# A change to a kernel

A Trainium2 kernel in Tile for eight cores. Each change is traced through the code before it is run; then its result is given, and at the end why.

## The reference

~~~python
import numpy as np
import jax
import jax.numpy as jnp
def _softmax(x, axis=-1):
    return jax.nn.softmax(x, axis=axis)
def _gelu(x):
    return jax.nn.gelu(x, approximate=True)
def _silu(x):
    return jax.nn.silu(x)
def _sigmoid(x):
    return jax.nn.sigmoid(x)
def _layernorm(x, axis=-1, eps=1e-05):
    m = jnp.mean(x, axis=axis, keepdims=True)
    v = jnp.var(x, axis=axis, keepdims=True)
    return (x - m) / jnp.sqrt(v + eps)
def _scatter_add(tgt, idx, src, axis=0):
    return tgt.at[idx].add(src)
def _segment_sum(src, seg, n):
    return jax.ops.segment_sum(src, seg, n)
kernel_name = 'mk_cond_seq_d1_seqx_r2_d9c5c8'
def setup_float32(seed: int=0):
    np.random.seed(seed)
    _w = jnp.asarray
    def _rec_inputs():
        import jax
        import jax.numpy as jnp
        _rk = jax.random.key(0)
        x = 7.22e-05 + 1 * jax.random.normal(jax.random.fold_in(_rk, 1), (2, 2048, 512), jnp.float32)
        _lenS = 2048 - jax.random.randint(jax.random.fold_in(_rk, 7), (2,), 0, max(1, 2048 // 4) + 1, jnp.int32)
        _lenS2 = 2048 - jax.random.randint(jax.random.fold_in(_rk, 8), (2,), 0, max(1, 2048 // 4) + 1, jnp.int32)
        cond_1024 = 0.00782532 + 1.00527 * jax.random.normal(jax.random.fold_in(_rk, 11), (2, 512), jnp.float32)
        return (x, cond_1024)
    x, cond_1024 = _rec_inputs()
    def _L0_cond_setup():
        import jax, jax.numpy as jnp
        import numpy as np
        H = 512
        NH = 16
        DH = H // NH
        MLP = 4 * H
        EPS = 1e-05
        def _ln(x):
            m = jnp.mean(x, axis=-1, keepdims=True)
            v = jnp.mean((x - m) ** 2, axis=-1, keepdims=True)
            return (x - m) * jax.lax.rsqrt(v + EPS)
        def _modulate(x, shift, scale):
            return x * (1.0 + scale[:, None, :]) + shift[:, None, :]
        key = jax.random.key(0)
        ks = jax.random.split(key, 12)
        s = 1.0 / np.sqrt(H)
        inp = {'x': jax.random.normal(ks[0], (8, 512, H), jnp.float32), 'c': jax.random.normal(ks[1], (8, H), jnp.float32), 'Wc': jax.random.normal(ks[2], (H, 6 * H), jnp.float32) * s, 'bc': jnp.zeros((6 * H,), jnp.float32), 'Wq': jax.random.normal(ks[3], (H, H), jnp.float32) * s, 'bq': jnp.zeros((H,), jnp.float32), 'Wk': jax.random.normal(ks[4], (H, H), jnp.float32) * s, 'bk': jnp.zeros((H,), jnp.float32), 'Wv': jax.random.normal(ks[5], (H, H), jnp.float32) * s, 'bv': jnp.zeros((H,), jnp.float32), 'Wo': jax.random.normal(ks[6], (H, H), jnp.float32) * s, 'bo': jnp.zeros((H,), jnp.float32), 'W1': jax.random.normal(ks[7], (H, MLP), jnp.float32) * s, 'b1': jnp.zeros((MLP,), jnp.float32), 'W2': jax.random.normal(ks[8], (MLP, H), jnp.float32) * (1.0 / np.sqrt(MLP)), 'b2': jnp.zeros((H,), jnp.float32)}
        return inp
    _L0_cond_all = _L0_cond_setup()
    _L0_cond_in = {k: v for k, v in _L0_cond_all.items() if k in ('Wc', 'bc', 'Wq', 'bq', 'Wk', 'bk', 'Wv', 'bv', 'Wo', 'bo', 'W1', 'b1', 'W2', 'b2')}
    del _L0_cond_all
    return {'x': x, 'cond_1024': cond_1024, 'L0_cond_Wc': _L0_cond_in['Wc'], 'L0_cond_bc': _L0_cond_in['bc'], 'L0_cond_Wq': _L0_cond_in['Wq'], 'L0_cond_bq': _L0_cond_in['bq'], 'L0_cond_Wk': _L0_cond_in['Wk'], 'L0_cond_bk': _L0_cond_in['bk'], 'L0_cond_Wv': _L0_cond_in['Wv'], 'L0_cond_bv': _L0_cond_in['bv'], 'L0_cond_Wo': _L0_cond_in['Wo'], 'L0_cond_bo': _L0_cond_in['bo'], 'L0_cond_W1': _L0_cond_in['W1'], 'L0_cond_b1': _L0_cond_in['b1'], 'L0_cond_W2': _L0_cond_in['W2'], 'L0_cond_b2': _L0_cond_in['b2']}
def reference_float32(x, cond_1024, L0_cond_Wc, L0_cond_bc, L0_cond_Wq, L0_cond_bq, L0_cond_Wk, L0_cond_bk, L0_cond_Wv, L0_cond_bv, L0_cond_Wo, L0_cond_bo, L0_cond_W1, L0_cond_b1, L0_cond_W2, L0_cond_b2):
    import jax
    import jax.numpy as jnp
    def _L0_cond_ref(x, c, Wc, bc, Wq, bq, Wk, bk, Wv, bv, Wo, bo, W1, b1, W2, b2):
        import jax, jax.numpy as jnp
        import numpy as np
        H = 512
        NH = 16
        DH = H // NH
        MLP = 4 * H
        EPS = 1e-05
        def _ln(x):
            m = jnp.mean(x, axis=-1, keepdims=True)
            v = jnp.mean((x - m) ** 2, axis=-1, keepdims=True)
            return (x - m) * jax.lax.rsqrt(v + EPS)
        def _modulate(x, shift, scale):
            return x * (1.0 + scale[:, None, :]) + shift[:, None, :]
        B, S, _ = x.shape
        c6 = jax.nn.silu(c) @ Wc + bc
        sh_msa, sc_msa, g_msa, sh_mlp, sc_mlp, g_mlp = jnp.split(c6, 6, axis=-1)
        xm = _modulate(_ln(x), sh_msa, sc_msa)
        q = (xm @ Wq + bq).reshape(B, S, NH, DH)
        k = (xm @ Wk + bk).reshape(B, S, NH, DH)
        v = (xm @ Wv + bv).reshape(B, S, NH, DH)
        q = q / DH
        w = jnp.einsum('bqhc,bkhc->bhqk', q, k)
        w = jax.nn.softmax(w, axis=-1)
        y = jnp.einsum('bhqk,bkhc->bqhc', w, v).reshape(B, S, H)
        x = x + g_msa[:, None, :] * (y @ Wo + bo)
        xm2 = _modulate(_ln(x), sh_mlp, sc_mlp)
        h = jax.nn.gelu(xm2 @ W1 + b1, approximate=False)
        x = x + g_mlp[:, None, :] * (h @ W2 + b2)
        return x
    x = _L0_cond_ref(x, cond_1024, L0_cond_Wc, L0_cond_bc, L0_cond_Wq, L0_cond_bq, L0_cond_Wk, L0_cond_bk, L0_cond_Wv, L0_cond_bv, L0_cond_Wo, L0_cond_bo, L0_cond_W1, L0_cond_b1, L0_cond_W2, L0_cond_b2)
    return x
_drawn_inputs = setup_float32
def setup_float32(seed=0):
    import zlib
    import numpy as np
    out = dict(_drawn_inputs(seed))
    spreads = {'L0_cond_bc': (0.0, 0.1),
     'L0_cond_bq': (0.0, 0.8),
     'L0_cond_bk': (0.0, 0.8),
     'L0_cond_bv': (0.0, 0.1),
     'L0_cond_bo': (0.0, 0.1),
     'L0_cond_b1': (0.0, 0.1),
     'L0_cond_b2': (0.0, 0.1)}
    factors = {'L0_cond_Wq': 4.643, 'L0_cond_Wk': 4.55}
    for name, (base, spread) in spreads.items():
        noise = np.random.default_rng([zlib.crc32(name.encode()), seed]).standard_normal(out[name].shape)
        drawn = base * np.exp(spread * noise) if base else spread * noise
        out[name] = jnp.asarray(drawn.astype(out[name].dtype))
    for name, factor in factors.items():
        out[name] = (out[name] * factor).astype(out[name].dtype)
    return out
def setup_inputs():
    return {k: jnp.asarray(v).astype(jnp.bfloat16) for k, v in setup_float32(0).items()}
def reference(**inputs):
    out = reference_float32(**{k: v.astype(jnp.float32) for k, v in inputs.items()})
    return jax.tree.map(lambda v: v.astype(jnp.bfloat16), out)
~~~

## The kernel

This version passes the check below. Parts that the changes do not touch are left out, as marked.

~~~python
import contextlib
from concourse import bass, mybir
from concourse.libnrt import (
    TRN2_NUM_CORES_PER_NODE,
    PhysicalAddress,
    get_dma_mask_from_physical,
    logical_to_physical_core_id,
)
from concourse.kernels.custom_comms.operand import DstId, remote_transfer
BF = mybir.dt.bfloat16
F32 = mybir.dt.float32
ALU = mybir.AluOpType
AF = mybir.ActivationFunctionType
ET = mybir.EngineType
NODE = TRN2_NUM_CORES_PER_NODE
GROUPS = [list(range(8))]
S = 2048
H = 512
EPS = 1e-5
LMIN = 1e-26
LMAX = 1e30
BQ = [512, 512, 512, 256, 256]
SL = [0, 1, 2, 3, 3]
RO = [0, 0, 0, 0, 64]
BR = [n // 4 for n in BQ]
NQB = 5
NCH = 4
PLAIN = (0, 1, 2, 3, 4, 5, 8, 12, 13)
PSUM = bass.MemoryType.PSUM
def input_shard_spec():
    return {}
def _phys(arm, rank):
    node_id_4 = arm.node_id_4
    lg = arm.logical % NODE
    return logical_to_physical_core_id(lg - lg % 8 + rank, node_id_4 & 1, trn_type="TRN2")
def _pick(ps, pd, taken, n):
    free = get_dma_mask_from_physical(ps, pd) & ~taken
    mine = [e for e in range(16) if free >> e & 1][:n]
    assert len(mine) == n, (ps, pd, hex(free))
    return sum(1 << e for e in mine)
def kernel(tc, ins, outs):
    nc = tc.nc
    out = outs[0]
    ins = {k: v[(slice(None),) * len(v.shape)] for k, v in ins.items()}
    x = ins["x"].rearrange("b s f -> (b s) f")
    Wc, bc = ins["L0_cond_Wc"], ins["L0_cond_bc"]
# ... lines 47 to 54 left out
    with es:
# ... lines 56 to 58 left out
        cst = es.enter_context(tc.tile_pool(name="cst", bufs=1))
        sm = es.enter_context(tc.tile_pool(name="sm", bufs=6))
        pp = es.enter_context(tc.tile_pool(name="pp", bufs=6))
        yp = es.enter_context(tc.tile_pool(name="yp", bufs=2))
        ps_s = es.enter_context(tc.tile_pool(name="ps_s", bufs=3, space=PSUM))
        ps_a = es.enter_context(tc.tile_pool(name="ps_a", bufs=1, space=PSUM))
        ps_m = es.enter_context(tc.tile_pool(name="ps_m", bufs=1, space=PSUM))
        early = contextlib.ExitStack()
        def T(shape, dt, name):
            return cst.tile(shape, dt, name=name)
        def mm(o, l, r, a, z, **kw):
            nc.tensor.matmul(o, l, r, start=a, stop=z, **kw)
        def bank(shape, dt):
            return ps_m.tile(shape, dt, name="ps")
# ... lines 73 to 75 left out
        qS = [T([128, 512], BF, f"qS{c}") for c in range(NCH)]
        va = [T([128, 4, 4, 33], BF, f"va{c}") for c in range(NCH)]
        xnT = [T([128, 4, 512], BF, f"xnT{c}") for c in range(NCH)]
        wcgf = T([128, 16 * H], BF, "wcg")
        wcg = wcgf[:].rearrange("p (k n) -> p k n", k=4)
        wo = T([128, 4, H], BF, "wo")
        w1 = T([128, 4, 2048], BF, "w1")
        w2 = T([128, 16, H], BF, "w2")
        b1T = T([128, 16], BF, "b1T")
        bcT = T([128, 24], BF, "bcT")
# ... lines 86 to 91 left out
        RL = T([128, 2 * NQB, 4, 2, 1], F32, "RL")
# ... lines 93 to 100 left out
        xs = early.enter_context(tc.tile_pool(name="xs", bufs=16))
        ea = early.enter_context(tc.tile_pool(name="ea", bufs=1))
        xw = early.enter_context(tc.tile_pool(name="xw", bufs=4))
        wca = ea.tile([128, 4, 1024], BF, name="wca")
        wqkv = [ea.tile([128, 4, 128], BF, name=f"w{n}") for n in "qkv"]
# ... lines 106 to 112 left out
        def load_x(t):
            xt[t] = xs.tile([128, H], BF, name="xx")
            nc.sync.dma_start(out=xt[t][:], in_=x[bass.ds(bat * S + t * 128, 128), :])
        def load_w(i, W):
            nc.sync.dma_start(out=wqkv[i][:], in_=W.rearrange("(k p) n -> p k n", p=128)[:, :, bass.ds(grp * 128, 128)])
# ... lines 118 to 141 left out
        wps = [ps_a.tile([128, 512], F32, name="acc")]
        def warmup(n):
            ps = wps[0]
            for _ in range(n):
                mm(ps[:], warm[:, 0:128], warm[:], True, True)
        c6T = T([128, 24], F32, "c6T")
        def cond_cols(j0, j1, w, wo_):
            ps = bank([128, 512], F32)
            for j in range(j0, j1):
                for k in range(4):
                    mm(ps[:, j - j0:j - j0 + 1], w[:, k, j * 128 - wo_:(j + 1) * 128 - wo_], sT[:, k:k + 1], k == 0, k == 3)
            nc.vector.tensor_add(c6T[:, j0:j1], ps[:, 0:j1 - j0], bcT[:, j0:j1])
        def stats(src, mv, ro=slice(0, 128)):
            st = sm.tile([128, 6], F32, name="st")
            nc.vector.bn_stats(st[ro], src)
            nc.vector.bn_aggr(mv, st[ro])
        def rstd(mv, rs, n, ro=slice(0, 128)):
            ve = sm.tile([128, 4], F32, name="ve")
            nc.vector.tensor_scalar_add(ve[ro, 0:n], mv, EPS)
            nc.gpsimd.tensor_tensor(rs, ve[ro, 0:n], mhalf[ro, 0:n], op=ALU.pow)
        xnt = {}
        lnp = {}
        def ln_stats(p, i=None):
            if i != 1:
                lnp[p] = sm.tile([128, 4, 2], F32, name="mv"), sm.tile([128, 4], F32, name="rs")
            mv, rs = lnp[p]
            for t in range(2) if i is None else (i,):
                stats(xt[2 * p + t][:], mv[:, t])
            if i != 0:
                rstd(mv[:, 0:2, 1], rs[:, 0:2], 2)
        def ln_norm(p, e1):
            mv, rs = lnp[p]
            for i, eng in ((0, nc.vector), (1, e1)):
                xnt[2 * p + i] = xw.tile([128, H], BF, name="xn")
                eng.tensor_scalar(xnt[2 * p + i][:], xt[2 * p + i][:], mv[:, i, 0:1], rs[:, i:i + 1],
                                  op0=ALU.subtract, op1=ALU.mult)
        def transposes(pt, t0):
            for i in range(2):
                for k in range(4):
                    nc.tensor.transpose(pt[:, k, i * 128:(i + 1) * 128], xnt[t0 + i][:, k * 128:(k + 1) * 128], ident[:])
        nc.vector.memset(warm[:], 0.0)
        warmup(16)
        mv0 = sm.tile([128, 4, 2], F32, name="mv")
        rs0 = sm.tile([128, 4], F32, name="rs")
# ... lines 186 to 192 left out
        def silu_c():
            nc.scalar.activation(ec[:], cT[:], AF.Exp, scale=-1.0)
            nc.vector.tensor_scalar_add(ec[:], ec[:], 1.0)
            nc.vector.reciprocal(rc[:], ec[:])
            nc.vector.tensor_mul(sT[:], rc[:], cT[:])
        silu_c()
        stats(xt[2][:], mv0[:, 2])
        ln_norm(0, nc.vector)
        stats(xt[3][:], mv0[:, 3])
        rstd(mv0[:, 2:4, 1], rs0[:, 2:4], 2)
        lnp[1] = mv0[:, 2:4], rs0[:, 2:4]
        pt0 = ps_s.tile([128, 2, 4, 256], BF, name="sp")
# ... lines 205 to 210 left out
        nc.vector.tensor_copy(shb[:], c6T[:, 0:4])
        ln_norm(1, nc.vector)
        warmup(3)
        transposes(pt0[:, 1], 2)
        psb = bank([128, 512], F32)
        for i in (1, 0, 2):
            for k in range(4):
                mm(psb[:, i:i + 1], wqkv[i][:, k], shb[:, k:k + 1], k == 0, k == 3)
        cqkv = T([128, 3], F32, "cqkv")
        for k in range(4):
            nc.scalar.activation(wmq[:, k, 0:128], wqkv[0][:, k], AF.Copy, scale=sc1[:, k:k + 1])
        for k in range(4):
            nc.vector.tensor_scalar_mul(wmk[:, k, 0:128], wqkv[1][:, k], sc1[:, k:k + 1])
# ... lines 224 to 227 left out
        def proj(ps, w, o, c):
            for k in range(4):
                mm(ps, w[:, k, o:o + 128], xnT[c][:, k], k == 0, k == 3)
        warmup(2)
        pkk = ps_s.tile([128, 2, 512], F32, name="sp")
        pkq = ps_s.tile([128, 2, 512], F32, name="sp")
        proj(pkk[:, 0], wmk, 0, 0)
        proj(pkq[:, 0], wmq, 0, 0)
        ln_stats(2, 0)
        nc.vector.tensor_scalar_add(kT[0][:], pkk[:, 0], cqkv[:, 1:2])
        ln_stats(2, 1)
        nc.scalar.activation(qT[0][:], pkq[:, 0], AF.Identity, bias=cqkv[:, 0:1])
        ln_norm(2, nc.vector)
        ln_stats(3)
        half = {}
        def v_proj(c, hf):
            if hf == 0:
                half["v"] = bank([128, 4, 128], F32)
            ps = half["v"]
            for t in range(2 * hf, 2 * hf + 2):
                for k in range(4):
                    mm(ps[:, t], xnT[c][:, k, t * 128:(t + 1) * 128], wmv[:, k], k == 0, k == 3)
            if hf:
                nc.vector.tensor_copy(va[c][:, :, :, 0:32], ps[:].rearrange("p t (h d) -> p t h d", h=4))
        def chunk_T(c, h):
            if c == 1 and h == 1:
                pt = ps_a.tile([128, 4, 256], BF, name="acc")
            else:
                pt = bank([128, 4, 256], BF)
            transposes(pt, c * 4 + 2 * h)
            nc.vector.tensor_copy(xnT[c][:, :, h * 256:(h + 1) * 256], pt[:])
        def dup(dst, src):
            nc.sync.dma_start(out=dst[64:128, :], in_=src[0:64, :])
            nc.sync.dma_start(out=dst[0:64, :], in_=src[64:128, :])
        def chunk_P(w, dst, dS, i, c, hf):
            if hf == 0:
                half["p"] = bank([128, 512], F32)
            ps = half["p"]
            for k in range(2 * hf, 2 * hf + 2):
                mm(ps[:], w[:, k], xnT[c][:, k], k == 0, k == 3)
            if hf:
                nc.vector.tensor_scalar_add(dst[c][:], ps[:], cqkv[:, i:i + 1])
                dup(dS[c], dst[c])
        def chunk_K(c, hf):
            chunk_P(wmk, kT, kS, 1, c, hf)
            if hf:
                load_gates(c)
        def chunk_Q(c, hf):
            chunk_P(wmq, qT, qS, 0, c, hf)
        segs = [(0, [0]), (0, [1]), (1, [0]), (0, [2]), (1, [1]), (0, [3]), (1, [2, 3])]
        segs += [(q, [0, 1, 2, 3]) for q in range(2, NQB)]
        seq = []
        for q, cs in segs:
# ... lines 281 to 284 left out
        NIT = len(seq)
# ... lines 286 to 290 left out
        def qk_mm(tiles, q, pr, kt, plain):
            n = BQ[q]
            nk = 512 // n
            def qcols(t, r):
                if n == 512:
                    return t[r:r + 32, :]
                return t[r:r + 32, :].rearrange("p (s u c) -> p u s c", u=2, c=64)[:, q - 3]
            for kk in range(nk):
                for odd in range(2):
                    k1 = kt + odd * nk + kk
                    own = (pr == 0) != bool(odd) or plain
                    base = pr * 64 if plain else odd * 64
                    k_, q_ = (kT, qT) if own else (kS, qS)
                    for h in range(2):
                        r = base + h * 32
                        mm(tiles[odd][:, h, kk * n:(kk + 1) * n], k_[k1 // 4][r:r + 32, (k1 % 4) * 128:(k1 % 4 + 1) * 128],
                           qcols(q_[SL[q]], r), True, True, tile_position=(r, 0))
        def emit_qk(j):
            q, pr, kt = seq[j][:3]
            tiles = [ps_s.tile([128, 2, 512], F32, name="sp") for _ in range(2)]
            qk_mm(tiles, q, pr, kt, j in PLAIN)
            slots[j] = tiles
        def emit_exp(j, i):
            p = pp.tile([128, 2, 512], BF, name="p")
            nc.scalar.activation(p[:], slots[j][i][:], AF.Exp, scale=1.0 / 32.0)
            ptl[j, i] = p
        def emit_pv(j):
# ... lines 318 to 320 left out
            if first:
                accs[0] = ps_a.tile([128, 512], F32, name="acc")
            acc = accs[0][:, 0:264].rearrange("p (s h d) -> p s h d", s=4, h=2)
            for i in range(2):
                p = ptl.pop((j, i))
                for kk in range(nk):
                    kt = kt0 + i * nk + kk
                    for h in range(2):
                        for s in range(ns):
                            mm(acc[:, s, h], p[:, h, (kk * ns + s) * 128:(kk * ns + s + 1) * 128], va[kt // 4][:, kt % 4, pr * 2 + h],
                               first and i == 0 and kk == 0 and h == 0 and s == 0, last and i == 1 and kk == nk - 1,
                               skip_group_check=True)
            if not last:
                return
            src = acc
            if not fin or cont:
                src = accS[q][pr]
                if cont:
                    nc.vector.tensor_add(src[:], acc, src[:])
                else:
                    nc.vector.tensor_copy(src[:], acc)
                if not fin:
                    return
            if q not in ys:
                ys[q] = yp.tile([128, 4, 4, 32], BF, name="y")
# ... lines 346 to 349 left out
        st = {}
        def y_T(q):
            ns = BQ[q] // 128
            if q == NQB - 1:
                pt = ps_s.tile([128, 2, 8, 128], BF, name="sp")[:, 0, 0:4]
            else:
                pt = bank([128, 4, 128], BF)
            for s in range(ns):
                nc.tensor.transpose(pt[:, s], ys[q][:, s].rearrange("p h d -> p (h d)"), ident[:])
            yT = yp.tile([128, 512], BF, name="yT")
            nc.vector.tensor_scalar_add(yT[:, 0:BQ[q]].rearrange("p (s f) -> p s f", f=128), pt[:, 0:ns], cqkv[:, 2:3])
            exchange(q, yT)
        def exchange(q, yT):
            tcc = st["cc"]
            arr = tcc.sems[q]
            R = BR[q]
# ... lines 366 to 378 left out
            tcc.wait_inc(arr, 16, acquire=[yall[:, SL[q], :, RO[q]:RO[q] + R]])
        def gather(q, ot, h0, n, sem):
            tcc = st["cc"]
            g = gath[q][h0 // 256] if n == 256 else gath[q]
            arr = tcc.sems[sem]
            inc = tcc.remote_dma_broadcast_einops(g[:], ot, remote_sem=arr, repeat="R p f -> S p R f")
            tcc.wait_inc(arr, inc, acquire=[g[:]])
            for b in range(2):
                nc.sync.dma_start(out=out[b, q * 512:q * 512 + 512, h0:h0 + n].rearrange("(s p) f -> p s f", p=128),
                                  in_=g[:, b * 4:b * 4 + 4])
        def mlp(q):
            d = st.setdefault("d34", {}) if q >= 3 else {}
            wk = st["wk"]
            R = BR[q]
            sl = SL[q]
            ro = slice(RO[q], RO[q] + R)
            al = slice(0, RO[q] + R)
            def wo_mm(i, ps=None):
                if i == 0:
                    d["wops"] = bank([128, 512], F32) if ps is None else ps
                ps = d["wops"]
                st["open"] = i == 0
                if q == 4 and i == 0:
                    mm(ps[al], ident[:], xo[:, sl], True, False)
                for g in range(2 * i, 2 * i + 2):
                    mm(ps[al], yall[:, sl, g, al], wo[:, g], g == 0 and q < 4, g == 3)
                if i == 0:
                    return
                if q < 3:
                    d["x1"] = wk.tile([128, H], F32, name="x1")
                elif q == 3:
                    d["x1"] = T([128, H], F32, "x1l")
                if q < 4:
                    x1 = d["x1"]
                    nc.vector.tensor_add(x1[ro], ps[ro], xo[ro, sl])
                else:
                    x1 = ps
                mv = sm.tile([128, 4, 2], F32, name="mv")
                rs = sm.tile([128, 4], F32, name="rs")
                stats(x1[ro], mv[ro, 0], ro)
                rstd(mv[ro, 0:1, 1], rs[ro, 0:1], 1, ro)
                d["mv"] = mv, rs
            def norm2():
                x1, (mv, rs) = d["x1"] if q < 4 else d["wops"], d["mv"]
                if q < 4:
                    d["xn"] = wk.tile([128, H], BF, name="xn2")
                xn = d["xn"]
                nc.vector.tensor_scalar(xn[ro], x1[ro], mv[ro, 0, 0:1], rs[ro, 0:1], op0=ALU.subtract, op1=ALU.mult)
            def add_b2():
                x1 = d["x1"]
                nc.vector.tensor_add(x1[ro], (x1 if q < 4 else d["wops"])[ro], gbias[ro, 1])
            d["add_b2"] = add_b2
            def tr():
                xn = d["xn"]
                if q == NQB - 1:
                    pts = [ps_s.tile([128, 2, 8, 128], BF, name="sp") for _ in range(2)]
                    pt = [pts[k % 2][:, 0, k // 2, al] for k in range(4)]
                else:
                    pt_ = bank([128, 4, 128], BF)
                    pt = [pt_[:, k, al] for k in range(4)]
                for k in range(4):
                    nc.tensor.transpose(pt[k], xn[al, k * 128:(k + 1) * 128], ident[al, al])
                if q == NQB - 1:
                    xm = d["xm"] = [wk.tile([128, 128], BF, name=f"xm{k}")[:, 0:R] for k in range(4)]
                else:
                    xm_ = wk.tile([128, 4, 128], BF, name="xm")
                    xm = d["xm"] = [xm_[:, k, 0:R] for k in range(4)]
                for k in range(4):
                    if q == NQB - 1 and k % 2:
                        nc.scalar.activation(xm[k], pt[k][:, ro], AF.Identity, scale=st["sc2"][:, k:k + 1], bias=c6T[:, 12 + k:13 + k])
                        continue
                    nc.vector.tensor_scalar(xm[k], pt[k][:, ro], st["sc2"][:, k:k + 1], c6T[:, 12 + k:13 + k], op0=ALU.mult, op1=ALU.add)
                if q < 4:
                    d["hb"] = wk.tile([128, 16, 128], F32, name="hb")
            def w1_mm(i, ph=None):
                m4 = i // 2
                if i % 2 == 0:
                    d["ph"] = bank([128, 4, 128], F32) if ph is None else ph.rearrange("p (m t) -> p m t", m=4)
                ph = d["ph"]
                st["open"] = i % 2 == 0
                for mmi in range(2 * (i % 2), 2 * (i % 2) + 2):
                    m = m4 * 4 + mmi
                    for k in range(4):
                        mm(ph[:, mmi, 0:R], w1[:, k, m * 128:(m + 1) * 128], d["xm"][k], k == 0, k == 3)
                if i % 2 == 0:
                    return
                nc.vector.tensor_tensor(d["hb"][:, m4 * 4:m4 * 4 + 4, ro], ph[:, :, 0:R],
                                        b1T[:, m4 * 4:m4 * 4 + 4].unsqueeze(2).broadcast_to([128, 4, R]), op=ALU.add)
            def gelu(a, z):
                if "hT" not in d:
                    d["hT"] = wk.tile([128, 16, 128], BF, name="hT")
                nc.scalar.activation(d["hT"][:, a:z, ro], d["hb"][:, a:z, ro], AF.Gelu)
            def w2_mm(i, n, po=None):
                if i == 0:
                    d["po"] = bank([128, 512], F32) if po is None else po
                st["open"] = i < n - 1
                for m in range(16 * i // n, 16 * (i + 1) // n):
                    mm(d["po"][:], d["hT"][:, m], w2[:, m], m == 0, m == 15)
                if i == n - 1:
                    ot = wk.tile([128, H], BF, name="ot")
                    nc.vector.tensor_add(ot[:], d["po"][:], d["x1"][:])
                    glist.append((q, ot[:]))
            def w2_tail(hf):
                c = slice(hf * 256, hf * 256 + 256)
                po = ps_s.tile([128, 2, 512], F32, name="sp")
                for m in range(16):
                    mm(po[:, 0, 0:256], d["hT"][:, m], w2[:, m, c], m == 0, m == 15)
                ot = wk.tile([128, 256], BF, name=f"ot{hf}")
                nc.vector.tensor_add(ot[:], po[:, 0, 0:256], d["x1"][:, c])
                gather(3, ot[:], hf * 256, 256, NQB + 3 + hf)
            st["w2_tail"] = w2_tail
            return wo_mm, tr, w1_mm, gelu, w2_mm, norm2, d["add_b2"]
        wl = {}
        out_rows = out[:, :, :].rearrange("b s f -> (b s) f")
        W1v = W1.rearrange("(k p) n -> p k n", p=128)
        W2v = W2.rearrange("(k p) n -> p k n", p=128)
        def load_gates(i):
            if i == 0:
                nc.sync.dma_start(out=wcg[:, :, 0:1024], in_=Wcv[:, :, 1024:2048])
            elif i == 1:
                nc.sync.dma_start(out=wcg[:, :, 1024:2048], in_=Wcv[:, :, 2048:3072])
                nc.sync.dma_start(out=bcT[:, 8:24], in_=bcv[:, 8:24])
                for i_, src in enumerate((bc[1024:1536], bc[2560:3072], bo, b2)):
                    nc.sync.dma_start(out=bcast[:, i_], in_=src.unsqueeze(0).broadcast_to([128, H]))
            elif i == 2:
                nc.sync.dma_start(out=wo[:], in_=Wo.rearrange("(k p) n -> p k n", p=128))
                nc.sync.dma_start(out=w1[:, :, 0:1024], in_=W1v[:, :, 0:1024])
            else:
                for q in range(4):
                    nc.sync.dma_start(out=xo[:, q], in_=x[bass.ds(bat * S + q * 512 + grp * 128, 128), :])
                nc.sync.dma_start(out=b1T[:], in_=b1.rearrange("(j p) -> p j", p=128))
                nc.sync.dma_start(out=w1[:, :, 1024:2048], in_=W1v[:, :, 1024:2048])
        def load_w2():
            for a in range(2):
                nc.sync.dma_start(out=w2[:, a * 8:a * 8 + 8], in_=W2v[:, a * 8:a * 8 + 8])
        gb = T([128, 2, H], BF, "gb")
        gbias = T([128, 2, H], BF, "gbias")
        sTb = T([128, 4, 128], BF, "sTb")
        nc.gpsimd.tensor_copy(sTb[:], sT[:].unsqueeze(2).broadcast_to([128, 4, 128]))
        def cond2():
            cond_cols(12, 20, wcg, 1024)
            sc2 = st["sc2"] = T([128, 4], F32, "sc2")
            nc.vector.tensor_scalar_add(sc2[:], c6T[:, 16:20], 1.0)
        def gate(i, hf):
            c0 = (0, 1536)[i]
            if hf == 0:
                half["g"] = bank([128, 512], F32)
            ps = half["g"]
            for k in range(2 * hf, 2 * hf + 2):
                mm(ps[:], sTb[:, k], wcg[:, k, c0:c0 + H], k == 0, k == 3)
            if hf == 0:
                return
            nc.vector.tensor_add(gb[:, i], ps[:], bcast[:, i])
            nc.vector.tensor_mul(gbias[:, i], gb[:, i], bcast[:, 2 + i])
        def scale_wo(k):
            nc.vector.tensor_mul(wo[:, k], wo[:, k], gb[:, 0])
        def add_xo(q):
            nc.vector.tensor_add(xo[:, q], xo[:, q], gbias[:, 0])
        def scale_w2(a):
            nc.vector.tensor_mul(w2[:, a], w2[:, a], gb[:, 1])
        forced = {}
        def at(it, fn, *a):
            forced.setdefault(it, []).append((fn, a))
        at(0, chunk_T, 1, 0)
        at(0, chunk_T, 1, 1)
        at(1, chunk_K, 1, 0)
        at(1, chunk_K, 1, 1)
        for it, fn, *a in ((2, v_proj, 1), (4, chunk_Q, 1), (6, chunk_T, 2), (8, chunk_K, 2), (10, v_proj, 2),
                           (12, chunk_T, 3), (14, chunk_K, 3), (16, v_proj, 3), (18, gate, 0), (20, gate, 1),
                           (22, chunk_Q, 2), (26, chunk_Q, 3)):
            at(it, fn, *a, 0)
            at(it + 1, fn, *a, 1)
        at(11, load_w2)
        at(25, y_T, 0)
        at(24, cond2)
        for k in range(4):
            at(20 + k, scale_wo, k)
        for q in range(4):
            at(21 + q, add_xo, q)
        for k in range(16):
            at(22 + k, scale_w2, k)
        pend = []
        def bg(start, gap, cost, fn, *a):
            pend.append((start, gap, cost, fn, a))
        def open_late():
            early.close()
            st["wk"] = es.enter_context(tc.tile_pool(name="wk", bufs=2))
            st["cc"] = es_m.enter_context(tc.collective(replica_groups=GROUPS, shared_outs=[yall[:], flg[:]] + [g[:] for g in gath[:-1] + gath[-1]], sems=2 * NQB + 2))
        ms = {}
        def add_mlp(q, start):
            def first():
                ms[q] = mlp(q)
                ms[q][0](0)
            bg(start, 1, 0.53, first)
            bg(0, 0, 0.53, lambda: ms[q][0](1))
            bg(0, 1, 0.0, lambda: ms[q][5]())
            bg(0, 1, 0.3, lambda: ms[q][1]())
            for m4 in range(8):
                if m4 == 6:
                    bg(0, 0, 0.0, lambda: ms[q][6]())
                bg(0, 1 if m4 == 0 else 0, 0.53 if q < 3 else 0.3, lambda m4=m4: ms[q][2](m4))
            def last():
                for q_ in (0, 1):
                    ms[q_][3](0, 8)
                    ms[q_][3](8, 16)
                for i in range(8):
                    ms[0][4](i, 8)
            if q == 1:
                bg(0, 1, 1.0, last)
                for i in range(8):
                    bg(0, 1 if i == 0 else 0, 0.53, lambda i=i: ms[1][4](i, 8))
        add_mlp(0, 28)
        add_mlp(1, 36)
        add_mlp(2, 51)
        add_mlp(3, 59)
        emit_qk(0)
        dup(kS[0], kT[0])
        dup(qS[0], qT[0])
        load_gates(0)
        v_proj(0, 0)
        v_proj(0, 1)
        ln_norm(3, nc.vector)
        after = {2: [(ln_stats, 4)], 3: [(ln_norm, 4), (ln_stats, 5)], 4: [(ln_norm, 5)],
                 6: [(ln_stats, 6)], 7: [(ln_norm, 6)], 10: [(ln_stats, 7)], 11: [(ln_norm, 7)]}
        glist = []
        def try_g(j):
            if glist and not (ylist and j >= min(ylist[0][0], 64) - 4):
                q, ot = glist.pop(0)
                gather(q, ot, 0, H, NQB + q)
        ylist = [(33, 1), (49, 2), (57, 3)]
        def try_y(j):
            if ylist and j >= ylist[0][0] and not st.get("open"):
                y_T(ylist.pop(0)[1])
                return 0.3
            return 0.0
        def check_range():
            rl = RL[:].rearrange("p a b c o -> p (a b c o)")
            n = 2 * NQB * 8
            g1 = T([128, n], F32, "g1")
            nc.vector.tensor_scalar(g1[:], rl, 1.0 / LMAX, None, op0=ALU.is_ge)
            g2 = T([128, n], F32, "g2")
            nc.vector.scalar_tensor_tensor(g2[:], rl, 1.0 / LMIN, g1[:], op0=ALU.is_le, op1=ALU.mult)
            g3 = sm.tile([128, 1], F32, name="g3")
            nc.vector.tensor_reduce(g3[:], g2[:], axis=mybir.AxisListType.X, op=ALU.add)
            st["g3"] = g3, n
        def check_send():
            g3, n = st["g3"]
            pf = st["pf"] = ps_s.tile([128, 2, 512], F32, name="sp")
            mm(pf[0:1, 0, 0:1], g3[:], onec[:], True, True)
        def check_bcast():
            pf = st["pf"]
            fs = T([1, 16], F32, "fs")
            nc.vector.tensor_copy(fs[:], pf[0:1, 0, 0:1].broadcast_to([1, 16]))
            tcc = st["cc"]
            arr = tcc.sems[2 * NQB + 1]
            inc = tcc.remote_dma_broadcast_einops(flg[:], fs[:], remote_sem=arr, repeat="R p f -> S p R f")
            tcc.wait_inc(arr, inc, acquire=[flg[:]])
        def check_read():
            n = st["g3"][1]
            tot = T([1, 1], F32, "tot")
            nc.vector.tensor_reduce(tot[:], flg[:, :, 0], axis=mybir.AxisListType.X, op=ALU.add)
            flag = st["flag"] = T([1, 1], mybir.dt.int32, "flag")
            nc.vector.tensor_scalar(flag[:], tot[:], 8.0 * 128 * n, None, op0=ALU.not_equal)
        def dummy(j, cols):
            while cols < (1150 if j > 24 else 700):
                mm(accs[0][:, 264:512], warm[:, 0:128], warm[:, 0:248], False, False, skip_group_check=True)
                cols += 248
        cols_of = {chunk_T: 1024, chunk_K: 1024, chunk_Q: 1024, v_proj: 1024, gate: 1024, y_T: 512}
        last_it = -10
        spent = 0.0
        def run_one(j):
            nonlocal last_it, spent
            _, _, cost, fn, a = pend.pop(0)
            fn(*a)
            last_it = j
            spent += cost
            return cost
        for j in range(NIT + 1):
            if j < NIT:
                emit_exp(j, 0)
            if j + 1 < NIT:
                emit_qk(j + 1)
            if j < NIT:
                emit_exp(j, 1)
            spent = max(spent - (1.05 if j < 58 else 1.5), -0.2)
            work = 0.0
            if st.get("open") and pend and pend[0][1] == 0 and spent < 0.35:
                work += run_one(j)
            fcols = sum(cols_of.get(fn, 0) for fn, _ in forced.get(j, ()))
            if 1 <= j < NIT and seq[j - 1][4]:
                ready = pend and j >= pend[0][0] and j - last_it >= pend[0][1] and spent < 0.35
                dummy(j - 1, fcols + (work + (pend[0][2] if ready else 0)) * 1930)
            if j >= 1:
                emit_pv(j - 1)
            for fn, a in forced.get(j, ()):
                fn(*a)
            for fn, p in after.get(j, ()):
                if fn is ln_norm:
                    fn(p, nc.gpsimd if p > 3 else nc.vector)
                else:
                    fn(p)
            if j == 24:
                open_late()
            try_g(j)
            y_ = try_y(j)
            work += y_
            spent += y_
            while pend and j >= pend[0][0] and j - last_it >= pend[0][1] and spent < 0.35:
                work += run_one(j)
                y_ = try_y(j)
                work += y_
                spent += y_
            if 0 < j < NIT and not seq[j - 1][4]:
                dummy(j - 1, fcols + work * 1930)
        y_T(NQB - 1)
        check_range()
        nc.scalar.activation(tiny[:], tiny[:], AF.Gelu)
        for i in range(4):
            ms[2][3](4 * i, 4 * i + 4)
        po2 = ps_a.tile([128, 512], F32, name="acc")
        for i in range(2):
            ms[2][4](i, 8, po2)
        for _, _, _, fn, a in pend:
            fn(*a)
        ms[3][3](0, 8)
        ms[3][3](8, 16)
        wo_mm, tr, w1_mm, gelu, w2_mm, norm2, add_b2 = mlp(NQB - 1)
        for i in range(2, 4):
            ms[2][4](i, 8)
        wo_mm(0)
        wo_mm(1)
        for i in range(4, 7):
            ms[2][4](i, 8)
        norm2()
        ms[2][4](7, 8)
        while glist:
            q, ot = glist.pop(0)
            gather(q, ot, 0, H, NQB + q)
        check_send()
        wps[0] = po2
        tr()
        add_b2()
        check_bcast()
        warmup(2)
        for m4 in range(4):
            ph = ps_s.tile([128, 2, 512], F32, name="sp")[:, 0]
            w1_mm(2 * m4, ph)
            w1_mm(2 * m4 + 1)
        for m4 in range(4):
            gelu(m4 * 4, m4 * 4 + 4)
        w2_tail = st["w2_tail"]
        w2_tail(0)
# ... lines 731 to 733 left out
        def slow_path():
            wk = st["wk"]
            X = mybir.AxisListType.X
# ... lines 737 to 741 left out
            nc.sync.dma_start(out=wo[:], in_=Wo.rearrange("(k p) n -> p k n", p=128))
            nc.sync.dma_start(out=w2[:], in_=W2v)
            cv = T([128, 4], F32, "cv")
            pbuf = xo[:, 0:4].rearrange("p a (b c) -> p (a b) c", c=128)
            pT = yall[:, 0:4].rearrange("p a b c -> p (a b) c")
            qt = T([128, 128], BF, "qt")
            with tc.For_i(0, 2, 1) as b:
# ... lines 749 to 756 left out
                for i, c0 in enumerate((0, 1536)):
                    ps = bank([128, 512], F32)
                    for k in range(4):
                        mm(ps[:], sTb[:, k], wcg[:, k, c0:c0 + H], k == 0, k == 3)
                    nc.vector.tensor_add(gb[:, i], ps[:], bcast[:, i])
                for c in range(NCH):
                    with tc.For_i(0, 4, 1) as t:
                        xx = wk.tile([128, H], BF, name="ot")
                        nc.sync.dma_start(out=xx[:], in_=x[bass.ds(b * S + c * 512 + t * 128, 128), :])
                        mv = sm.tile([128, 4, 2], F32, name="mv")
                        rs = sm.tile([128, 4], F32, name="rs")
                        stats(xx[:], mv[:, 0])
                        rstd(mv[:, 0:1, 1], rs[:, 0:1], 1)
                        xn = wk.tile([128, H], BF, name="xn2")
                        nc.vector.tensor_scalar(xn[:], xx[:], mv[:, 0, 0:1], rs[:, 0:1], op0=ALU.subtract, op1=ALU.mult)
                        pt = bank([128, 4, 128], BF)
                        for k in range(4):
                            nc.tensor.transpose(pt[:, k], xn[:, k * 128:(k + 1) * 128], ident[:])
                        nc.vector.tensor_copy(xnT[c][:, :, bass.ds(t * 128, 128)], pt[:])
                with tc.For_i(0, 4, 1) as g:
# ... lines 777 to 798 left out
                    for c in range(NCH):
                        with tc.For_i(0, 4, 1) as t:
                            nc.vector.tensor_copy(qt[:], qT[c][:, bass.ds(t * 128, 128)])
                            for h in range(4):
                                r = h * 32
                                sps = [ps_s.tile([128, 2, 512], F32, name="sp") for _ in range(2)]
# ... lines 805 to 807 left out
                                m2 = sm.tile([128, 4], F32, name="m2")
# ... lines 809 to 820 left out
                                acc = ps_a.tile([128, 512], F32, name="acc")
                                for kt in range(16):
                                    mm(acc[:, 0:33], pT[:, kt], va[kt // 4][:, kt % 4, h], kt == 0, kt == 15)
                                rl = sm.tile([128, 1], F32, name="rlf")
# ... lines 825 to 828 left out
                for hf in range(2):
                    with tc.For_i(0, 8, 1) as t:
                        xx = wk.tile([128, H], BF, name="ot")
                        nc.sync.dma_start(out=xx[:], in_=x[bass.ds(b * S + hf * 1024 + t * 128, 128), :])
                        yc = wk.tile([128, H], BF, name="xn2")
# ... lines 834 to 837 left out
                        xm = wk.tile([128, 4, 128], BF, name="xm")
# ... lines 839 to 843 left out
                        x1 = wk.tile([128, H], F32, name="x1")
# ... lines 845 to 847 left out
                        mv = sm.tile([128, 4, 2], F32, name="mv")
                        rs = sm.tile([128, 4], F32, name="rs")
                        stats(x1[:], mv[:, 0])
                        rstd(mv[:, 0:1, 1], rs[:, 0:1], 1)
                        xn = wk.tile([128, H], BF, name="xn2")
# ... lines 853 to 856 left out
                        xm = wk.tile([128, 4, 128], BF, name="xm")
# ... lines 858 to 860 left out
                        hb = wk.tile([128, 16, 128], F32, name="hb")
# ... lines 862 to 869 left out
                        hT = wk.tile([128, 16, 128], BF, name="hT")
# ... lines 871 to 874 left out
                        o1 = wk.tile([128, H], F32, name="x1")
                        nc.vector.tensor_add(o1[:], po[:], bcast[:, 3])
                        nc.vector.tensor_mul(o1[:], o1[:], gb[:, 1])
                        ot = wk.tile([128, H], BF, name="ot")
# ... lines 879 to 884 left out
~~~

## The check

Each version is built for the chip and then run in the instruction-level simulator with its race detector on. The run must end, and the outputs must be finite and agree with the reference within bounds. A version can fail by a data race, a semaphore race, a deadlock, NaN or inf, wrong values, a read of memory that it has not written, or a refusal by the build. The simulator fills memory that was never written with NaN and refuses most reads of bytes that still belong to an earlier tile. Tile gives a tile its slot at its first write; tiles of one tag take their slots in the order in which the code first writes them, while other ready work may be reordered; a deadlock over slots is found when the kernel is built.

## Change 1, to the kernel above

~~~diff
--- before.py
+++ after.py
@@ -25,7 +25,7 @@
 BR = [n // 4 for n in BQ]
 NQB = 5
 NCH = 4
-PLAIN = (0, 1, 2, 3, 4, 5, 8, 12, 13)
+PLAIN = (0, 1, 2, 3, 4, 5, 8, 9, 12, 13)
 PSUM = bass.MemoryType.PSUM
 def input_shard_spec():
     return {}
@@ -238,7 +238,6 @@
         ln_stats(2, 1)
         nc.scalar.activation(qT[0][:], pkq[:, 0], AF.Identity, bias=cqkv[:, 0:1])
         ln_norm(2, nc.vector)
-        ln_stats(3)
         half = {}
         def v_proj(c, hf):
             if hf == 0:
@@ -250,7 +249,7 @@
             if hf:
                 nc.vector.tensor_copy(va[c][:, :, :, 0:32], ps[:].rearrange("p t (h d) -> p t h d", h=4))
         def chunk_T(c, h):
-            if c == 1 and h == 1:
+            if False:
                 pt = ps_a.tile([128, 4, 256], BF, name="acc")
             else:
                 pt = bank([128, 4, 256], BF)
@@ -423,6 +422,11 @@
                 if q < 4:
                     d["xn"] = wk.tile([128, H], BF, name="xn2")
                 xn = d["xn"]
+                if q == 4:
+                    nb = sm.tile([128, 4], F32, name="ve")
+                    nc.vector.tensor_scalar(nb[ro, 0:1], mv[ro, 0, 0:1], rs[ro, 0:1], -1.0, op0=ALU.mult, op1=ALU.mult)
+                    nc.scalar.activation(xn[ro], x1[ro], AF.Identity, scale=rs[ro, 0:1], bias=nb[ro, 0:1])
+                    return
                 nc.vector.tensor_scalar(xn[ro], x1[ro], mv[ro, 0, 0:1], rs[ro, 0:1], op0=ALU.subtract, op1=ALU.mult)
             def add_b2():
                 x1 = d["x1"]
@@ -540,23 +544,25 @@
         def at(it, fn, *a):
             forced.setdefault(it, []).append((fn, a))
         at(0, chunk_T, 1, 0)
-        at(0, chunk_T, 1, 1)
-        at(1, chunk_K, 1, 0)
-        at(1, chunk_K, 1, 1)
-        for it, fn, *a in ((2, v_proj, 1), (4, chunk_Q, 1), (6, chunk_T, 2), (8, chunk_K, 2), (10, v_proj, 2),
-                           (12, chunk_T, 3), (14, chunk_K, 3), (16, v_proj, 3), (18, gate, 0), (20, gate, 1),
-                           (22, chunk_Q, 2), (26, chunk_Q, 3)):
+        at(0, ln_stats, 3, 1)
+        at(0, ln_norm, 3, nc.vector)
+        at(1, chunk_T, 1, 1)
+        at(2, chunk_K, 1, 0)
+        at(2, chunk_K, 1, 1)
+        for it, fn, *a in ((3, v_proj, 1), (5, chunk_Q, 1), (7, chunk_T, 2), (9, chunk_K, 2), (11, v_proj, 2),
+                           (13, chunk_T, 3), (15, chunk_K, 3), (17, v_proj, 3), (19, gate, 0), (21, gate, 1),
+                           (23, chunk_Q, 2), (27, chunk_Q, 3)):
             at(it, fn, *a, 0)
             at(it + 1, fn, *a, 1)
         at(11, load_w2)
-        at(25, y_T, 0)
-        at(24, cond2)
+        at(26, y_T, 0)
+        at(25, cond2)
         for k in range(4):
-            at(20 + k, scale_wo, k)
+            at(21 + k, scale_wo, k)
         for q in range(4):
-            at(21 + q, add_xo, q)
+            at(22 + q, add_xo, q)
         for k in range(16):
-            at(22 + k, scale_w2, k)
+            at(24 + k, scale_w2, k)
         pend = []
         def bg(start, gap, cost, fn, *a):
             pend.append((start, gap, cost, fn, a))
@@ -587,7 +593,7 @@
                 bg(0, 1, 1.0, last)
                 for i in range(8):
                     bg(0, 1 if i == 0 else 0, 0.53, lambda i=i: ms[1][4](i, 8))
-        add_mlp(0, 28)
+        add_mlp(0, 29)
         add_mlp(1, 36)
         add_mlp(2, 51)
         add_mlp(3, 59)
@@ -597,7 +603,7 @@
         load_gates(0)
         v_proj(0, 0)
         v_proj(0, 1)
-        ln_norm(3, nc.vector)
+        ln_stats(3, 0)
         after = {2: [(ln_stats, 4)], 3: [(ln_norm, 4), (ln_stats, 5)], 4: [(ln_norm, 5)],
                  6: [(ln_stats, 6)], 7: [(ln_norm, 6)], 10: [(ln_stats, 7)], 11: [(ln_norm, 7)]}
         glist = []
@@ -640,7 +646,7 @@
             flag = st["flag"] = T([1, 1], mybir.dt.int32, "flag")
             nc.vector.tensor_scalar(flag[:], tot[:], 8.0 * 128 * n, None, op0=ALU.not_equal)
         def dummy(j, cols):
-            while cols < (1150 if j > 24 else 700):
+            while cols < (1150 if j > 24 or j < 3 else 700):
                 mm(accs[0][:, 264:512], warm[:, 0:128], warm[:, 0:248], False, False, skip_group_check=True)
                 cols += 248
         cols_of = {chunk_T: 1024, chunk_K: 1024, chunk_Q: 1024, v_proj: 1024, gate: 1024, y_T: 512}
@@ -660,7 +666,7 @@
                 emit_qk(j + 1)
             if j < NIT:
                 emit_exp(j, 1)
-            spent = max(spent - (1.05 if j < 58 else 1.5), -0.2)
+            spent = max(spent - (1.05 if j < 58 else 2.0), -0.2)
             work = 0.0
             if st.get("open") and pend and pend[0][1] == 0 and spent < 0.35:
                 work += run_one(j)
@@ -677,7 +683,7 @@
                     fn(p, nc.gpsimd if p > 3 else nc.vector)
                 else:
                     fn(p)
-            if j == 24:
+            if j == 25:
                 open_late()
             try_g(j)
             y_ = try_y(j)
@@ -696,15 +702,9 @@
         for i in range(4):
             ms[2][3](4 * i, 4 * i + 4)
         po2 = ps_a.tile([128, 512], F32, name="acc")
-        for i in range(2):
+        wo_mm, tr, w1_mm, gelu, w2_mm, norm2, add_b2 = mlp(NQB - 1)
+        for i in range(4):
             ms[2][4](i, 8, po2)
-        for _, _, _, fn, a in pend:
-            fn(*a)
-        ms[3][3](0, 8)
-        ms[3][3](8, 16)
-        wo_mm, tr, w1_mm, gelu, w2_mm, norm2, add_b2 = mlp(NQB - 1)
-        for i in range(2, 4):
-            ms[2][4](i, 8)
         wo_mm(0)
         wo_mm(1)
         for i in range(4, 7):
@@ -718,6 +718,10 @@
         wps[0] = po2
         tr()
         add_b2()
+        for _, _, _, fn, a in pend:
+            fn(*a)
+        ms[3][3](0, 8)
+        ms[3][3](8, 16)
         check_bcast()
         warmup(2)
         for m4 in range(4):
~~~

### Trace

1. Hunks in order.
 - `PLAIN` gains 9: step 9 reads kT/qT instead of kS/qS.
 - `ln_stats(3)` leaves the prologue, to be split into halves.
 - `chunk_T(1,1)` takes a ps_m bank, not ps_a's "acc".
 - `norm2` for q=4 becomes a ScalarE Identity with a new `nb` (tag "ve").
 - The `at` table moves mostly one trip later; `scale_w2` two.
 - `add_mlp(0)` starts at 29.
 - `ln_stats(3,0)` replaces the early `ln_norm(3)`.
 - `dummy` pads to 1150 for j<3.
 - The budget after 58 is 2.0.
 - `open_late` is at 25.
 - In the tail, `mlp(4)` is made earlier, `w2_mm` 0..3 of q=2 run on po2 together, and the drain of `pend` plus q=3's gelus move behind q=4's `tr()` and `add_b2()`.

2. Step numbering. The body of the `seq` loop is left out. A 512-row block takes 2 key tiles per step and pair, so 4 steps per chunk: q0 c0 is 0-3, q0 c1 4-7, q1 c0 8-11, q0 c2 12-15, q1 c1 16-19, q0 c3 20-23, q1 c2,3 24-31, q2 32-47, q3 48-55, q4 56-63. This agrees with `ylist` 33, 49, 57 and with the constant 64, so NIT is 64.

3. Are K, V and Q still written before use? `emit_qk(j+1)` precedes the forced work of trip j. kT[1] is finished at trip 2, and qk(4) is issued in trip 3. va[1] finishes at 4, and pv(4) comes in trip 5. Q1 finishes at 6, qk(8) in 7. K2 finishes at 10, qk(12) in 11; v2 at 12, pv(12) in 13. K3 finishes at 16, qk(20) in 19; v3 at 18, pv(20) in 21. Q2 at 24 and Q3 at 28 are ahead of 32 and 48. Step 9 reads kT[0] and qT[1], both written.

4. Does the layernorm split leave a gap? `ln_stats(3,0)` creates `lnp[3]`; trip 0 calls `ln_stats(3,1)`, which runs rstd, then `ln_norm(3, nc.vector)`. `chunk_T(1,1)` in trip 1 reads xnt 6 and 7. For the four "xn" slots: pair 6 is written in `after[7]`, behind forced `chunk_T(2,0)`, which consumes pair 4. Pair 7 at 11 follows `chunk_T(2,1)` at 8. No slot cycle arises.

5. ps_m has one slot, so no other bank may open between two halves. Trips 3-4 v, 5-6 Q, 7, 8 T, 9-10 K, 11-12 v, 13, 14 T, 15-16 K, 17-18 v, 19-20 and 21-22 gates, 23-24 Q, 25 cond2, 26 y_T, 27-28 Q, 29 mlp(0). These do not interleave.

6. Weights: gb[:,0] is ready at 20 and `scale_wo` starts at 21; gb[:,1] at 22, `scale_w2` 24..39. The first `w2_mm` is in `last`, which step 8 places at 45. `open_late` at 25 precedes `y_T(0)` at 26, which needs `st["cc"]`. The extra dummy columns write acc 264:512, which the evacuation of 0:264 does not read.

7. New ScalarE op: PSUM rows 64:128 in, bf16 SBUF rows 64:128 out, scale and bias as [64,1] pointers. (x·rs) + (-mean·rs) is the same normalisation, and the Trainium skill's ScalarE page says identity sits in every table set. `nb` is written just before it. Legal.

8. The moved drain: what is left in `pend` when the loop ends, and does it share state with q=4? `d = st.setdefault("d34", {}) if q >= 3 else {}` gives q=3 and q=4 one dict. Budget by hand:
 - j=29: A, B (0.86). 30: norm2. 31: tr. 32: w1 0,1. 33: y_T(1), w1 2. 34: 3,4. 35: 5, add_b2, 6. 36: w1 7.
 - mlp(1): 37 A,B; 38; 39; 40-44 w1. Sums that land at 0.35 may go either way in floating point; both ways end with w1 7 at 44. `last` at 45, w2 pieces 46-50, y_T(2) at 50.
 - mlp(2): 51 A,B; 52; 53; 54 onward w1; both roundings finish w1 7 at 58, with y_T(3) at 57.
 - mlp(3): 59 A,B (spent -0.2 to 0.86). 60 norm2. 61 tr. From here cost is 0.3: 62 gives -0.2, 0.1, 0.4, so w1 0,1. 63: w1 2,3. 64: w1 4,5, then spent is 0.4 and the loop stops.
 Left in `pend`: add_b2, w1_mm(6), w1_mm(7). The budget of 2.0 does not help: 0.4-1.5 is already clamped to -0.2.

9. Does it matter? In the tail, q=4's `tr()` executes `xm = d["xm"] = [wk.tile([128, 128], BF, name=f"xm{k}")[:, 0:R] ...]` in the shared dict. Afterwards the drain calls q=3's `w1_mm(6)`, which evaluates `mm(ph[:, mmi, 0:R], w1[...], d["xm"][k], ...)` at call time. `d["xm"]` is now q=4's list. R is 64 for both, so shapes match and nothing is refused. The add of `w1_mm(7)` goes to `d["hb"][:, 12:16, 0:64]`. Hidden units 1536..2047 of q=3's 64 rows are thus computed from q=4's tokens. `ms[3][3](8, 16)` passes them through gelu, and `w2_tail` sums m=12..15 into rows 0:64.

10. Could another line restore it? `d["xm"]` is assigned only in `tr`, and q=3's `tr` ran at trip 61. Previously the drain preceded `mlp(NQB - 1)`, so it still saw q=3's list. Tile orders accesses by tile, and the tile named is the wrong one; the race detector has nothing to report.

11. Other shared names: `add_b2` of q=3 touches x1[0:64], of q=4 x1[64:128]. q=4's `tr` reads all of xn, whose first half q=3 wrote at trip 60. `wops` is released by `add_b2` before w1_mm(6) asks for ps_m. pf, pts and ph fit three ps_s slots in order, so the tail has no cycle. The unseen parts of exchange and emit_pv do not bear on this.

12. Weighing: one fault, certain on every schedule because Python fixes it. A quarter of the MLP sum in an eighth of all rows comes from wrong tokens: finite, but of the order of a few tenths against outputs of order one. Forecast: wrong values.

Verdict before the run: it gives wrong values (chance of passing: 4 in 100).

### Result

The version gave wrong values.

~~~text
AssertionError: relative error 7.972130e-02 > 2e-2
assert 0.07972130386178351 < 0.02
~~~

## Trying a fix

Step 9 found this fault: the 7.972130e-02 against the bound 2e-2 comes from q=3's `w1_mm(6)` and `w1_mm(7)` reading q=4's `d["xm"]`. A key per block is needed; that keeps the moved drain, which reordering would undo.

~~~diff
--- before.py
+++ after.py
@@ -444,8 +444,8 @@
                     nc.tensor.transpose(pt[k], xn[al, k * 128:(k + 1) * 128], ident[al, al])
                 if q == NQB - 1:
-                    xm = d["xm"] = [wk.tile([128, 128], BF, name=f"xm{k}")[:, 0:R] for k in range(4)]
+                    xm = d["xm", q] = [wk.tile([128, 128], BF, name=f"xm{k}")[:, 0:R] for k in range(4)]
                 else:
                     xm_ = wk.tile([128, 4, 128], BF, name="xm")
-                    xm = d["xm"] = [xm_[:, k, 0:R] for k in range(4)]
+                    xm = d["xm", q] = [xm_[:, k, 0:R] for k in range(4)]
                 for k in range(4):
                     if q == NQB - 1 and k % 2:
@@ -464,5 +464,5 @@
                     m = m4 * 4 + mmi
                     for k in range(4):
-                        mm(ph[:, mmi, 0:R], w1[:, k, m * 128:(m + 1) * 128], d["xm"][k], k == 0, k == 3)
+                        mm(ph[:, mmi, 0:R], w1[:, k, m * 128:(m + 1) * 128], d["xm", q][k], k == 0, k == 3)
                 if i % 2 == 0:
                     return
~~~

Each block now reads the list its own `tr` stored, so the late drain uses q=3's tokens. No tile is added: q=3 has tag "xm" and q=4 has "xm0" to "xm3", so q=3's tile simply lives longer and no later fast-path tile wants its slot. `x1`, `hb` and `hT` stay shared by rows, as meant. The failing run already built and ended without a race. The remaining risk is a second numeric fault behind the error. Chance of passing: 92 in 100.

The patched version passed the check.

The run confirms the separate lists: with `d["xm", q]` the version passes the check; it was not run on a chip. The patch cures the fault, adds no order and keeps the moved drain and every other line of the change. Draining `pend` ahead of `mlp(NQB - 1)`, as before the change, would also mend it, at the price of part of the change, so a key per block is one cure, not needed as such. No run tested the other hunks alone.

## Why change 1 failed

A closure looks up a dict entry when it is called, not when it is queued. `st.setdefault("d34", {})` shares one dict between q=3 and q=4 so that `x1`, `xn`, `hb` and `hT` can be joined by rows. Before the change, the drain ahead of `mlp(NQB - 1)` and its `tr()` protected the shared key. The wrong operand is fixed in the program, so a chip would compute the same wrong rows (not run).

The trace in hindsight. The cause is the one reached. Steps 8 and 9 hold and decide it: three items left in `pend`, then the lookup after q=4's `tr`. Recounting trips 29 to 64, including the sums that land at 0.35, gives the same remainder. Step 2 inferred the trip numbering because the `seq` body is left out; the constants 33, 49, 57 and 64 agree with it. Step 12's size of the error was an estimate, and the message gives only the overall figure. The pass of the patched version does not separately prove the moved `at` table or the ScalarE `norm2`.

To carry over. When a change reorders calls of closures that share a dict, list each key that one block rebinds and check that no deferred call of the other block looks it up afterwards while it still needs its own block's value. Count by hand which calls are still queued.
